# A change to a kernel

A Trainium2 kernel in Tile. Each change is traced through the code before it is run; then its result is given, and at the end why.

## The inputs

The reference program's inputs, by name, type and shape:

~~~text
x: float32 [128, 64, 512]
itok_B_1_198: int32 [128]
L0_cond_weights: float32 [200, 64, 64]
L0_ffn_W1: float32 [2048, 512]
L0_ffn_b1: float32 [2048]
L0_ffn_W2: float32 [512, 2048]
L0_ffn_b2: float32 [512]
~~~

## The kernel

This version passes the check below. Parts that the changes do not touch are left out, as marked.

~~~python
from contextlib import ExitStack
import concourse.bass as bass
import concourse.tile as tile
from concourse import bass_isa, mybir
from concourse._compat import with_exitstack
from concourse.masks import make_identity
F32 = mybir.dt.float32
BF16 = mybir.dt.bfloat16
F32R = mybir.dt.float32r
F8 = mybir.dt.float8e4
I8 = mybir.dt.int8
I32 = mybir.dt.int32
AF = mybir.ActivationFunctionType
ALU = mybir.AluOpType
AX = mybir.AxisListType
PSUM = bass.MemoryType.PSUM
P = 128
THRESHOLD = 0.05
QMAX = 7.0
EPS = 1e-8
class InOrder:
    def __init__(self, tc, engine):
        self._tc, self._engine = tc, engine
    def __getattr__(self, name):
        make = getattr(self._engine, name)
        return lambda *args, **kw: self._tc.keep_in_program_order(make(*args, **kw))
# ... lines 27 to 38 left out
):
    nc = tc.nc
    pe, act, dve, pool, sp = (
        InOrder(tc, e) for e in (nc.tensor, nc.scalar, nc.vector, nc.gpsimd, nc.sync)
    )
    B, C, T = x.shape
    S, _, D = weights.shape
    H = W1.shape[0]
    assert 2 * C == P and 2 * D == P and W1.shape[1] == T and C == D
    NT = T // P
    NH = H // P
    PAIRS = 4
    BLK = PAIRS * P
    NB = B // (2 * PAIRS)
    NG = 4
    GH = NH // NG
    WCH = GH * T
    LAG = 2
    SEVEN = range(2, 13)
    HALF = BLK // 2
    const = ctx.enter_context(tc.tile_pool(name="const", bufs=1))
    big = ctx.enter_context(tc.tile_pool(name="big", bufs=20))
    gather = ctx.enter_context(tc.tile_pool(name="gather", bufs=PAIRS))
    half = ctx.enter_context(tc.tile_pool(name="half", bufs=10))
    ps_c = ctx.enter_context(tc.tile_pool(name="ps_c", bufs=2, space=PSUM))
    ps_h = ctx.enter_context(tc.tile_pool(name="ps_h", bufs=2, space=PSUM))
    ps_y = ctx.enter_context(tc.tile_pool(name="ps_y", bufs=1, space=PSUM))
    x_blk = x.rearrange("(n j p) c t -> n (p c) j t", j=PAIRS, p=2)
    out_blk = out.rearrange("(n j p) c t -> n (p c) j t", j=PAIRS, p=2)
    def pair_of_pairs(h):
        return slice(h * PAIRS // 2, (h + 1) * PAIRS // 2)
    def load_x(n):
        xt = big.tile([P, PAIRS, T], F32, tag="big", name=f"xt_{n}")
        for h in range(2):
            js = pair_of_pairs(h)
            sp.dma_start(out=xt[:, js, :], in_=x_blk[n][:, js, :])
        return [xt[:, pair_of_pairs(h), :] for h in range(2)]
    def half_x(n, h):
        xt = half.tile([P, PAIRS // 2, T], F32, tag="half", name=f"xt_{n}_{h}")
        sp.dma_start(out=xt, in_=x_blk[n][:, pair_of_pairs(h), :])
        return xt
    def split_x(n):
        return [half_x(n, h) for h in range(2)]
    first = big.tile([P, 5, max(B, P)], F32, tag="big", name="first")
    cond_i = first[:, 0, :B].bitcast(I32)
    sp.dma_start(out=cond_i, in_=conditions.partition_broadcast(P))
    nat1, nat2 = [], []
    PIECES = [[slice(0, GH)], [slice(0, GH)], [slice(0, 2), slice(2, GH)]]
    PIECES.append([slice(0, 2), slice(2, 3), slice(3, GH)])
    for g in range(NG):
        w = big.tile([P, GH, T], F32, tag="big", name=f"nat1_{g}")
        rows1 = W1[g * GH * P : (g + 1) * GH * P, :].rearrange("(k p) t -> p k t", p=P)
        for ks in PIECES[g]:
            sp.dma_start(out=w[:, ks, :], in_=rows1[:, ks, :])
        nat1.append(w)
    x_next = load_x(0)
    b1n = first[:NH, 4, :P]
    sp.dma_start(out=b1n, in_=b1.rearrange("(k p) -> k p", p=P))
    for g in range(NG):
        w = big.tile([P, NT, GH * P], F32, tag="big", name=f"nat2_{g}")
        sp.dma_start(
            out=w,
            in_=W2[:, g * GH * P : (g + 1) * GH * P].rearrange("(i p) h -> p i h", p=P),
        )
        nat2.append(w)
    b2b = const.tile([P, T], F32)
    sp.dma_start(out=b2b, in_=b2.partition_broadcast(P))
    ident_b = const.tile([P, P], BF16)
    make_identity(nc, ident_b)
    ident_f = const.tile([P, P], F32)
    make_identity(nc, ident_f)
    ones_b = const.tile([P, P], BF16)
    pool.memset(ones_b, 1.0)
    ones_f = const.tile([P, P], F32)
    pool.memset(ones_f, 1.0)
    chan = const.tile([P, 1], I32)
    for h in range(2):
        pool.iota(chan[h * C : (h + 1) * C, :], pattern=[[0, 1]], base=0, channel_multiplier=1)
    chan_f = const.tile([P, 1], F32)
    dve.tensor_copy(chan_f, chan)
    rows = const.tile([P, B // 2], I32)
    cond_f = first[:, 1, :B]
    dve.tensor_copy(cond_f, cond_i)
    wrap = first[:, 2, :B]
    dve.tensor_scalar(wrap, cond_f, 0.0, float(S), ALU.is_lt, ALU.mult)
    dve.tensor_tensor(cond_f, cond_f, wrap, ALU.add)
    dve.tensor_scalar(cond_f, cond_f, 0.0, float(S - 1), ALU.max, ALU.min)
    cond_2 = cond_f.rearrange("p (j two) -> p j two", two=2)
    def half_of(h):
        return slice(h * C, (h + 1) * C)
    for h in range(2):
        dve.tensor_scalar(
            rows[half_of(h), :],
            cond_2[half_of(h), :, h],
            float(C),
            chan_f[half_of(h), :],
            ALU.mult,
            ALU.add,
        )
    table = weights.rearrange("s c d -> (s c) d")
    diag = const.tile([P, PAIRS, P], F32)
    pool.memset(diag, 0.0)
    def fetch(n, j):
        pair = n * PAIRS + j
        wg = gather.tile([P, D], F32, tag="wg", name=f"wg_{pair}")
        pool.indirect_dma_start(
            out=wg[:, :],
            out_offset=None,
            in_=table,
            in_offset=bass.IndirectOffsetOnAxis(ap=rows[:, pair : pair + 1], axis=0),
        )
        return wg
    def place(j, wg):
        for h in range(2):
            pool.tensor_copy(diag[half_of(h), j, h * D : (h + 1) * D], wg[half_of(h), :])
    def parts(n):
        return [big.tile([P, NT, BLK], F32R, tag="big", name=f"x{k}_{n}") for k in range(2)]
    def split(src, hi, lo, engine=dve):
        act.copy(hi, src)
        engine.tensor_tensor(lo, src, hi, ALU.subtract)
    def pair_of(xt, j):
        return xt[j // 2][:, j % 2, :]
    def mix(xp, j, pc):
        for c in range(NT):
            pe.matmul(
                out=pc[:, c, :],
                lhsT=xp[:, c * P : (c + 1) * P],
                rhs=diag[:, j, :],
                start=True,
                stop=True,
            )
    def condition(n, j, xp, two):
        pc = ps_c.tile([P, NT, P], F32, tag="pc", name=f"pc_{n}_{j}")
        mix(xp, j, pc)
        split(pc, *(t[:, :, j * P : (j + 1) * P] for t in two))
    w1t = big.tile([P, NH, NT, P], F8, tag="big", name="w1t")
    w1t_f = w1t.rearrange("p h c k -> p h (c k)")
    w2t = big.tile([P, NH, T], F8, tag="big", name="w2t")
    def spread(top1, out, wide_top):
        dve.tensor_copy(wide_top, top1.to_broadcast([P, P]))
        tops = ps_c.tile([P, P], F32, tag="pc", name=f"tops_{out.name}")
        pe.transpose(tops, wide_top, ident_f)
        return tops
    def thresholds(w, top, room):
        top1 = const.tile([P, 1], F32, name=f"top1_{w}")
        dve.tensor_reduce(top1, top, AX.X, ALU.max)
        delta = const.tile([P, 1], F32, name=f"delta_{w}")
        tops = spread(top1, delta, room)
        yield
        dve.tensor_reduce(delta, tops, AX.X, ALU.max)
        dve.tensor_scalar(delta, delta, THRESHOLD, None, ALU.mult)
        minus = const.tile([P, 1], F32, name=f"minus_{w}")
        dve.tensor_scalar(minus, delta, -1.0, None, ALU.mult)
        yield delta, minus
    def alpha_of(w, sums, count):
        dve.tensor_scalar(count, count, 1.0, None, ALU.max)
        dve.reciprocal(count, count)
        alpha = const.tile([P, 1], F32, name=f"alpha_{w}")
        dve.tensor_tensor(alpha, sums, count, ALU.mult)
        return alpha
    def turn(dst, src, name):
        pt = ps_c.tile([P, len(src), NT, P], BF16, tag="pc", name=f"pt_{name}")
        for i, tiles in enumerate(src):
            for c, t in enumerate(tiles):
                pe.transpose(pt[:, i, c, :], t, ident_b)
        return lambda engine, dst=dst, i=slice(0, len(src)): (
            engine.copy(dst, pt[:, i], saturate=False)
            if engine is act
            else engine.tensor_copy(dst, pt[:, i], saturate=False)
        )
    def turn1(g, i, sign):
        hc = g * GH + 2 * i
        return turn(
            w1t[:, hc : hc + 2],
            [
                [sign[:, (2 * i + k) * T + c * P :][:, :P] for c in range(NT)]
                for k in range(2)
            ],
            f"1_{g}_{i}",
        )
    def turn2(g, i, sign):
        hc = g * GH + 2 * i
        return turn(
            w2t[:, hc : hc + 2].rearrange("p k (c d) -> p k c d", c=NT),
            [
                [sign[:, c * GH * P + (2 * i + k) * P :][:, :P] for c in range(NT)]
                for k in range(2)
            ],
            f"2_{g}_{i}",
        )
    def flat(w):
        return w.rearrange("p a b -> p (a b)")
    signs = [big.tile([P, 2, WCH], BF16, tag="big", name=f"signs_{i}") for i in range(2)]
    junk = big.tile([P, 2, WCH], BF16, tag="big", name="junk")
    above, above_last = junk[:, 0, :], junk[:, 1, :]
    top_1 = const.tile([P, sum(map(len, PIECES))], F32)
    sums1 = const.tile([P, NG], F32)
    def sign1(g):
        act.activation(signs[g // 2][:, g % 2, :], flat(nat1[g]), AF.Sign)
    def abs1(g):
        if g == NG - 1:
            mags.append(big.tile([P, GH, T], F32, tag="big", name="mag"))
        else:
            mags.append(nat1[g])
        act.activation(flat(mags[g]), flat(nat1[g]), AF.Abs)
    mags = []
    idle = ps_h.tile([P, T], F32, tag="ph", name="idle")
    pool.memset(above[:, :T], 1.0)
    for _ in range(52):
        pe.matmul(out=idle, lhsT=ones_b, rhs=above[:, :T], start=True, stop=True)
    at = 0
    for g in range(NG):
        for ks in PIECES[g]:
            dve.tensor_reduce(
                top_1[:, at : at + 1],
# ... lines 254 to 259 left out
        if g < NG - 1:
            sign1(g)
            abs1(g)
    fetched = [fetch(0, j) for j in range(PAIRS)]
    for j in range(PAIRS):
        place(j, fetched[j])
    fetched = [fetch(1, j) for j in range(PAIRS)]
    two_next = parts(0)
    pcs = []
    def mix0(j):
        pc = ps_y.tile([P, NT, P], F32, tag=f"py{j}", name=f"pc_0_{j}")
        mix(pair_of(x_next, j), j, pc)
        pcs.append(pc)
    def hi0(j):
        act.copy(two_next[0][:, :, j * P : (j + 1) * P], pcs[j])
    def lo0(j):
        part = slice(j * P, (j + 1) * P)
        dve.tensor_tensor(
            two_next[1][:, :, part], pcs[j], two_next[0][:, :, part], ALU.subtract
        )
    find = thresholds("w1", top_1, first[:, 3, :P])
    next(find)
    delta1, minus1 = next(find)
    mix0(0)
    mix0(1)
    hi0(0)
    hi0(1)
    tern1 = {}
    def mask1(g, part=slice(0, WCH)):
        if g not in tern1:
            tern1[g] = big.tile([P, 2, WCH], BF16, tag="big", name=f"tern1_{g}")
        dve.tensor_scalar(
            tern1[g][:, 0, part], flat(mags[g])[:, part], delta1, None, ALU.is_gt
        )
    def signed1(g, part=slice(0, WCH)):
        both = tern1[g]
        dve.tensor_tensor(
            both[:, 1, part], both[:, 0, part], signs[g // 2][:, g % 2, part], ALU.mult
        )
    def count1(g, number, first, final):
        for i in range(WCH // T):
            pe.matmul(
                out=number,
                lhsT=ones_b,
                rhs=tern1[g][:, 0, i * T : (i + 1) * T],
                start=(first and i == 0),
                stop=(final and i == WCH // T - 1),
            )
    def above1(g):
        act.activation(
            above, flat(mags[g]), AF.Relu, bias=minus1, accum_out=sums1[:, g : g + 1]
        )
    parts1 = slice(0, WCH // 2), slice(WCH // 2, WCH)
    mask1(0, parts1[0])
    signed1(0, parts1[0])
    turned = turn1(0, 0, tern1[0][:, 1, :])
    lo0(0)
    lo0(1)
    mix0(2)
    mix0(3)
    pb = ps_c.tile([P, NH], F32, tag="pc", name="pb")
    pe.transpose(pb, b1n, ident_f[:NH, :NH])
    b1t = const.tile([P, NH], F32)
    wf1 = [half.tile([P, 2, NT, P], F32R, tag="half", name=f"wf1_{i}") for i in range(2)]
    w1f = [wf1[i // 2][:, i % 2] for i in range(4)]
    turned(act, w1f[0], 0)
    hi0(2)
    hi0(3)
    turned(act)
    sign1(3)
    lo0(2)
    lo0(3)
    mask1(0, parts1[1])
    signed1(0, parts1[1])
    dve.tensor_copy(b1t, pb)
    cond = {0: two_next}
    hidden = {}
    wide1 = {(0, 0): w1f[0]}
# ... lines 338 to 340 left out
    ymax = const.tile([P, NB + 1, PAIRS], F32)
    alpha = {}
    def widen1(n, hc):
        w = w1f[hc % 4] if n == 0 else w1f[hc % 2]
        pool.tensor_copy(w, w1t[:, hc])
        wide1[n, hc] = w
    def widen2(n, hc):
        if n == 0 and hc < NH - LAG:
            w = w2f[hc % 4]
        elif n == NB - 1 and hc == NH - 1:
            w = flat(w1f[0])
        else:
            w = w2f[hc % 2]
        pool.tensor_copy(w, w2t[:, hc])
        wide2[n, hc] = w
    def layer1(n, hc, ph, pieces=1):
        w = wide1.pop((n, hc))
        for i in range(pieces):
            part = slice(i * BLK // pieces, (i + 1) * BLK // pieces)
            for c in range(NT):
                for k in range(2):
                    pe.matmul(
                        out=ph[:, part],
                        lhsT=w[:, c, :],
                        rhs=cond[n][k][:, c, part],
                        start=(c == 0 and k == 0),
                        stop=(c == NT - 1 and k == 1),
                    )
    def bend(n, hc, ph, two, hf, engine=dve):
        act.activation(hf, ph, AF.Gelu, bias=b1t[:, hc : hc + 1], scale=alpha[1])
        if engine is None:
            act.copy(two[0], hf)
            open_low[n, hc] = lambda: dve.tensor_tensor(two[1], hf, two[0], ALU.subtract)
        else:
            split(hf, *two, engine)
        hidden[n, hc] = two
    open_low = {}
    def low(n, hc):
        open_low.pop((n, hc), lambda: None)()
    def layer2(n, hc, js=range(PAIRS)):
        two = hidden[n, hc]
        w = wide2[n, hc]
        if n not in ypsum:
            ypsum[n] = [
                ps_y.tile([P, T], F32, tag=f"py{j}", name=f"py{j}_{n}") for j in range(PAIRS)
            ]
        for j in js:
            for k in range(2):
                pe.matmul(
                    out=ypsum[n][j],
                    lhsT=two[k][:, j * P : (j + 1) * P],
                    rhs=w,
                    start=(hc == 0 and k == 0),
                    stop=(hc == NH - 1 and k == 1),
                )
    def result(n, j):
        if j == 0:
            ys.append(big.tile([P, PAIRS, T], F32, tag="big", name=f"y{n}"))
        dve.scalar_tensor_tensor(
            ys[n][:, j, :], ypsum[n][j], alpha[2], b2b, ALU.mult, ALU.add
        )
    def largest(n, j):
        dve.tensor_reduce(
            ymax[:, n, j : j + 1], ys[n][:, j, :], AX.X, ALU.max, apply_absolute_value=True
        )
    waiting = {}
    pairs0 = {}
    rings = [half.tile([P, 2, BLK], F32, tag="half", name=f"ring_{i}") for i in range(2)]
    ring = [rings[i // 2][:, i % 2, :] for i in range(4)]
    def early(hc):
        slot = (hc + 1) % 5
        if slot < 2:
            ph = ps_h.tile([P, BLK], F32, tag="ph", name=f"ph_0_{hc}")
        else:
            ph = ps_y.tile([P, BLK], F32, tag=f"py{slot - 2}", name=f"ph_0_{hc}")
        layer1(0, hc, ph, 2 if hc == 0 else 1)
        waiting[hc] = ph
    def early_bend(hc):
        if hc % 2 == 0:
            pairs0[hc // 2] = big.tile([P, 2, 2, BLK], F32R, tag="big", name=f"h_{hc}")
        h = pairs0[hc // 2]
        bend(
            0,
            hc,
            waiting.pop(hc),
            [h[:, hc % 2, k, :] for k in range(2)],
            ring[hc % 4],
            pool if hc in (0, 2, 4, 6, 8, 12, 14) else dve,
        )
    def alpha_1():
        total = ps_c.tile([P, NG], F32, tag="pc", name="total1")
        pe.matmul(out=total, lhsT=ones_f, rhs=sums1, start=True, stop=True)
        count = const.tile([P, 1], F32, name="count1")
        dve.tensor_reduce(count, number, AX.X, ALU.add)
        count_last = const.tile([P, 1], F32, name="count1_last")
        dve.tensor_reduce(count_last, number_last, AX.X, ALU.add)
        kept = const.tile([P, 1], F32, name="kept1")
        dve.tensor_reduce(kept, total, AX.X, ALU.add)
        dve.scalar_tensor_tensor(kept, count, delta1, kept, ALU.mult, ALU.add)
        dve.tensor_tensor(count, count, count_last, ALU.add)
        alpha[1] = alpha_of("w1", kept, count)
    top_2 = const.tile([P, NG], F32)
    delta = []
    signs2 = {}
    sums2 = const.tile([P, 2, NG], F32)
    def largest2(g):
        dve.tensor_reduce(
            top_2[:, g : g + 1], flat(nat2[g]), AX.X, ALU.max, apply_absolute_value=True
        )
    def signed2(g):
        delta2, minus2 = delta
        both = big.tile([P, 2, WCH], BF16, tag="big", name=f"tern2_{g}")
        signs2[g] = both
        dve.tensor_scalar(both[:, 0, :], flat(nat2[g]), minus2, None, ALU.is_lt)
        yield
        dve.scalar_tensor_tensor(
            both[:, 1, :], flat(nat2[g]), delta2, both[:, 0, :], ALU.is_gt, ALU.subtract
        )
        yield
    def sum2(g):
        both = signs2[g]
        act.activation(
            both[:, 0, :], both[:, 1, :], AF.Square, accum_out=sums2[:, 1, g : g + 1]
        )
        dve.tensor_tensor_reduce(
            out=flat(nat2[g]),
            in0=flat(nat2[g]),
            in1=both[:, 1, :],
            scale=1.0,
            scalar=0.0,
            op0=ALU.mult,
            op1=ALU.add,
            accum_out=sums2[:, 0, g : g + 1],
        )
    def alpha_2():
        total = ps_c.tile([P, 2, NG], F32, tag="pc", name="total2")
        pe.matmul(
            out=total.rearrange("p a g -> p (a g)"),
            lhsT=ones_f,
            rhs=sums2.rearrange("p a g -> p (a g)"),
            start=True,
            stop=True,
        )
        both = const.tile([P, 2], F32, name="both2")
        dve.tensor_reduce(both, total, AX.X, ALU.add)
        alpha[2] = alpha_of("w2", both[:, 0:1], both[:, 1:2])
    widen1(0, 1)
    early(0)
    mask1(1)
    turned = turn1(0, 1, tern1[0][:, 1, :])
    turned(act)
    widen1(0, 2)
    number = ps_y.tile([P, T], F32, tag="py3", name="number")
    count1(0, number, True, False)
    signed1(1)
    abs1(3)
    mask1(2)
    above1(0)
    above1(1)
    early(1)
    turned = turn1(1, 0, tern1[1][:, 1, :])
    count1(1, number, False, False)
    widen1(0, 3)
    mask1(3)
    turned(act)
    above1(2)
    early(2)
    widen1(0, 4)
    dve.tensor_tensor_reduce(
        out=above_last,
        in0=flat(mags[3]),
        in1=tern1[3][:, 0, :],
        scale=1.0,
        scalar=0.0,
        op0=ALU.mult,
        op1=ALU.add,
        accum_out=sums1[:, 3:4],
    )
    turned = turn1(1, 1, tern1[1][:, 1, :])
    count1(2, number, False, True)
    number_last = ps_c.tile([P, T], F32, tag="pc", name="number_last")
    count1(3, number_last, True, True)
    early(3)
    turned(dve)
    widen1(0, 5)
    for j in range(PAIRS):
        place(j, fetched[j])
    alpha_1()
    signed1(2)
    early(4)
    largest2(0)
    early_bend(0)
    x_next = load_x(1)
    two_next = parts(1)
    wf2 = [half.tile([P, 2, T], F32R, tag="half", name=f"wf2_{i}") for i in range(2)]
    w2f = [wf2[i // 2][:, i % 2, :] for i in range(4)]
    find = thresholds("w2", top_2, above.bitcast(F32)[:, :P])
    made = {}
    puts = {}
    def put(key):
        puts.pop(key)(act)
    def ahead(hc):
        if hc in (6, 7):
            puts[hc] = turn1(2, hc - 6, tern1[2][:, 1, :])
        if hc in (10, 11):
            puts[hc] = turn1(3, hc - 10, tern1[3][:, 1, :])
        if hc == 14:
            puts["2a"] = turn2(0, 0, signs2[0][:, 1, :])
        if hc == 15:
            puts["2b"] = turn2(0, 1, signs2[0][:, 1, :])
    def behind(hc):
        if hc in (6, 8, 10, 11):
            put({8: 7}.get(hc, hc))
        if hc in (5, 6, 8):
            largest2({5: 1, 6: 2, 8: 3}[hc])
        if hc == 7:
            signed1(3)
        if hc == 10:
            next(find)
            delta.extend(next(find))
            made[0] = signed2(0)
            next(made[0])
        if hc == 11:
            next(made[0])
        if hc == 14:
            put("2a")
        if hc == 15:
            widen2(0, 0)
    for hc in range(5, NH):
        ahead(hc)
        early(hc)
        if hc + 1 < NH:
            widen1(0, hc + 1)
        early_bend(hc - 4)
        behind(hc)
    widen2(0, 1)
    made[1] = signed2(1)
    next(made[1])
    early_bend(NH - 4)
    early_bend(NH - 3)
    put("2b")
    next(made[1])
    early_bend(NH - 2)
    early_bend(NH - 1)
    for hc in range(NH - LAG):
        if hc + 2 < NH - LAG:
            widen2(0, hc + 2)
        layer2(0, hc)
        g, i = divmod(hc, GH)
        if g + 1 < NG and i in (1, 2):
            turn2(g + 1, i - 1, signs2[g + 1][:, 1, :])(act)
        if g + 2 < NG:
            if i == 0:
                made[g + 2] = signed2(g + 2)
            if i in (0, 2):
                next(made[g + 2])
        if hc in (1, 3, 5, 7):
            condition(1, hc // 2, pair_of(x_next, hc // 2), two_next)
        if 8 <= hc < 8 + NG:
            sum2(hc - 8)
    cond[1] = two_next
    x_next, two_next, fetched = [], [], []
    hf = ring
    widen1(1, 0)
    widen2(0, NH - LAG)
    w1p = w1t_f.rearrange("p (k two) m -> p k two m", two=2)
    a11, a12 = w1p[:, :, 0, : 2 * P], w1p[:, :, 0, 2 * P :]
    a21, a22 = w1p[:, :, 1, : 2 * P], w1p[:, :, 1, 2 * P :]
    extra = {}
    def combine():
        w1s = big.tile([P, NH // 2, 4, 2 * P], F8, tag="big", name="w1s")
        extra["w1s"] = w1s
        s1, s2, s4, s3 = (w1s[:, :, i, :] for i in range(4))
        for out, in0, in1, op in (
            (s1, a21, a22, ALU.add),
            (s2, s1, a11, ALU.subtract),
            (s4, a12, s2, ALU.subtract),
            (s3, a11, a21, ALU.subtract),
        ):
            dve.tensor_tensor(out, in0, in1, op, saturate=False)
            yield
    def groups(k):
        w1s = extra["w1s"]
        return (
            ((0, 0, T, w1t_f[:, 2 * k]),),
            ((1, 0, T // 2, w1s[:, k, 0]), (1, T // 2, T, w1t_f[:, 2 * k + 1, T // 2 :])),
            ((2, 0, T, flat(w1s[:, k, 1:3])),),
            ((3, 0, T // 2, w1s[:, k, 3]),),
        )
    def widen7(k, g):
        for i, lo, hi, src in groups(k)[g]:
            pool.tensor_copy(flat(w1f[i])[:, lo:hi], src)
    def parts7(n):
        return (
            big.tile([P, 2, NT, HALF], F32R, tag="big", name=f"xb_{n}"),
            [big.tile([P, 4, 2, HALF], F32R, tag="big", name=f"xt{k}_{n}") for k in range(2)],
            half.tile([P, 2, 2, HALF], F32R, tag="half", name=f"xl_{n}"),
        )
    def condition7(n, j, xp, two):
        xb, xts, xl = two
        cols = slice(j * C, (j + 1) * C)
        pc = ps_c.tile([P, NT, P], F32, tag="pc", name=f"pc_{n}_{j}")
# ... lines 643 to 657 left out
    def quarter_x(n, j):
        sp.dma_start(out=extra["x"][:, j % 2, :], in_=x_blk[n][:, j, :])
    def product(out, w, b, first):
        for c in range(2):
            for k in range(2):
                pe.matmul(
                    out=out,
                    lhsT=w[:, c, :],
                    rhs=b[k][:, c, :],
                    start=(first and c == 0 and k == 0),
                    stop=(c == 1 and k == 1),
                    skip_group_check=True,
                )
    def seven(n, k, behind, second):
# ... lines 672 to 679 left out
        def tokens(t):
            return t.rearrange("p (j h d) -> p h j d", j=PAIRS, h=2)
        def turned(t):
            return t.rearrange("p (j d) -> p j d", j=PAIRS)
        def bend7(i, h):
            two = half.tile([P, 2, BLK], F32R, tag="half", name=f"h_{n}_{2 * k + i}")
            bend(n, 2 * k + i, h, [two[:, q, :] for q in range(2)], h, None)
# ... lines 687 to 715 left out
        behind(5)
        return lambda: bend7(1, hb)
    steps = [(n, hc) for n in range(NB) for hc in range(NH)]
    again = []
    dying = [flat(t).bitcast(F32).rearrange("p (j t) -> p j t", j=PAIRS) for t in (w1t_f, w2t)]
    def lend(t, n, hc):
        if n == NB - 1 and hc % (NH // PAIRS) == NH // PAIRS - 1:
            j = hc // (NH // PAIRS)
            sp.dma_start(out=dying[t][:, j, :], in_=x_blk[3 + t][:, j, :])
    def eight(s):
        n, hc = steps[s]
# ... lines 727 to 736 left out
        if n + 1 < NB:
            if hc == 0:
                if n + 1 == SEVEN[0]:
                    extra["x"] = half.tile([P, 2, T], F32, tag="half", name="x_quarters")
# ... lines 741 to 753 left out
        ph = ps_h.tile([P, BLK], F32, tag="ph", name=f"ph_{n}_{hc}")
        layer1(n, hc, ph)
        two = half.tile([P, 2, BLK], F32R, tag="half", name=f"h_{n}_{hc}")
# ... lines 757 to 784 left out
    def pair(n, k, finish):
# ... lines 786 to 788 left out
        before = steps[s - 2], steps[s - 1]
        def second(i):
            layer2(*before[i // PAIRS], [i % PAIRS])
        def results(js):
            if before[1][1] == NH - 1:
                for j in js:
                    result(n - 1, j)
        def behind(i):
            if i == 0:
                finish()
                widen2(*before[1])
                if k == 0:
                    two_next.append(parts7(n + 1) if n + 1 in SEVEN else parts(n + 1))
            if i == 1:
                low(*before[1])
                if leaves:
                    widen1(n + 1, 0)
                else:
                    widen7(ahead, 1)
                    widen7(ahead, 0)
                if k < PAIRS:
                    fetched.append(fetch(n + 1, k))
                if 2 <= k < 2 + PAIRS:
                    place(k - 2, fetched[PAIRS * (n - 1) + k - 2])
            if i == 2:
                if parting:
                    parting.pop()()
                if k == 1:
                    quarter_x(n + 1, 0)
                    quarter_x(n + 1, 1)
                if k in (4, 5):
                    quarter_x(n + 1, k - 2)
                widen2(*steps[s])
                if not leaves:
                    widen7(ahead, 2)
            if i == 3:
                results(range(2))
            if i == 4:
                if not leaves:
                    widen7(ahead, 3)
                if 3 <= k < 3 + PAIRS:
                    xp = extra["x"][:, (k - 3) % 2, :]
                    if n + 1 in SEVEN:
                        parting.append(condition7(n + 1, k - 3, xp, two_next[-1]))
                    else:
                        condition(n + 1, k - 3, xp, two_next[-1])
                    cond[n + 1] = two_next[-1]
                if k in (1, 2):
                    for j in (2 * k - 2, 2 * k - 1):
                        largest(n - 1, j)
            if i == 5:
                results(range(2, PAIRS))
# ... lines 841 to 844 left out
    while s < len(steps):
        n, hc = steps[s]
        if n in SEVEN:
            if s == SEVEN[0] * NH:
                extra["xy"] = [ps_h.tile([P, BLK], F32, tag="ph", name=f"xy_{i}") for i in range(2)]
                extra["z"] = ps_c.tile([P, BLK], F32, tag="pc", name="z")
# ... lines 851 to 863 left out
    for _ in range(2):
# ... lines 865 to 869 left out
        for hc in range(NH - 1 - LAG, NH):
# ... lines 871 to 876 left out
    ymax1 = const.tile([P, 1], F32)
# ... lines 878 to 880 left out
    scale = const.tile([P, 1], F32, name="scale")
# ... lines 882 to 884 left out
    inverse = const.tile([P, 1], F32)
# ... lines 886 to 888 left out
    AHEAD = len(xs)
# ... lines 890 to 909 left out
_INS = [
# ... lines 911 to 918 left out
def kernel(**inputs):
    import numpy as np
    import concourse.bacc as bacc
    from concourse.bass_utils import run_bass_kernel_spmd
    nc = bacc.Bacc("TRN2", target_bir_lowering=False, num_devices=1)
    arrays, args = {}, []
    for name in _INS:
        a = np.ascontiguousarray(inputs[name])
        arrays[f"in_{name}"] = a
        args.append(
            nc.dram_tensor(
                f"in_{name}", a.shape, mybir.dt.from_np(a.dtype), kind="ExternalInput"
            ).ap()
        )
    shape = inputs["x"].shape
    args.append(nc.dram_tensor("out_0", shape, F32, kind="ExternalOutput").ap())
    with tile.TileContext(nc) as tc:
        tile_cond_ternary_ffn(tc, *args)
    r = run_bass_kernel_spmd(nc, [arrays], core_ids=[0])
    return r.results[0]["out_0"]
~~~

## The check

Each version is built for the chip and then run in the instruction-level simulator with its race detector on. The run must end, and the outputs must be finite and agree with the reference within bounds. A version can fail by a data race, a semaphore race, a deadlock, NaN or inf, wrong values, a read of memory that it has not written, or a refusal by the build. The simulator fills memory that was never written with NaN and refuses most reads of bytes that still belong to an earlier tile. Tile gives a tile its slot at its first write; tiles of one tag take their slots in the order in which the code first writes them, while other ready work may be reordered; a deadlock over slots is found when the kernel is built.

## Change 1, to the kernel above

~~~diff
--- before.py
+++ after.py
@@ -43,10 +43,9 @@
     )
     B, C, T = x.shape
     S, _, D = weights.shape
-    H = W1.shape[0]
-    assert 2 * C == P and 2 * D == P and W1.shape[1] == T and C == D
     NT = T // P
-    NH = H // P
+    NH = W1.shape[1]
+    assert 2 * C == P and 2 * D == P and C == D and W1.shape == (P, NH, NT, P)
     PAIRS = 4
     BLK = PAIRS * P
     NB = B // (2 * PAIRS)
@@ -79,62 +78,49 @@
         return xt
     def split_x(n):
         return [half_x(n, h) for h in range(2)]
-    first = big.tile([P, 5, max(B, P)], F32, tag="big", name="first")
-    cond_i = first[:, 0, :B].bitcast(I32)
-    sp.dma_start(out=cond_i, in_=conditions.partition_broadcast(P))
+    first = big.tile([P, 4, P], F32, tag="big", name="first")
+    cond_i, cond_f, wrap = (first[:, i, : B // 2] for i in range(3))
+    cond_i = cond_i.bitcast(I32)
+    act.dma_start(out=cond_i, in_=conditions)
     nat1, nat2 = [], []
     PIECES = [[slice(0, GH)], [slice(0, GH)], [slice(0, 2), slice(2, GH)]]
     PIECES.append([slice(0, 2), slice(2, 3), slice(3, GH)])
+    W1f = W1.rearrange("p k c h -> p k (c h)")
     for g in range(NG):
         w = big.tile([P, GH, T], F32, tag="big", name=f"nat1_{g}")
-        rows1 = W1[g * GH * P : (g + 1) * GH * P, :].rearrange("(k p) t -> p k t", p=P)
         for ks in PIECES[g]:
-            sp.dma_start(out=w[:, ks, :], in_=rows1[:, ks, :])
+            sp.dma_start(out=w[:, ks, :], in_=W1f[:, g * GH :, :][:, ks, :])
         nat1.append(w)
     x_next = load_x(0)
-    b1n = first[:NH, 4, :P]
-    sp.dma_start(out=b1n, in_=b1.rearrange("(k p) -> k p", p=P))
+    b1t = const.tile([P, NH], F32)
+    sp.dma_start(out=b1t, in_=b1)
     for g in range(NG):
-        w = big.tile([P, NT, GH * P], F32, tag="big", name=f"nat2_{g}")
-        sp.dma_start(
-            out=w,
-            in_=W2[:, g * GH * P : (g + 1) * GH * P].rearrange("(i p) h -> p i h", p=P),
-        )
+        w = big.tile([P, GH, T], F32, tag="big", name=f"nat2_{g}")
+        sp.dma_start(out=w, in_=W2[:, g * GH : (g + 1) * GH, :])
         nat2.append(w)
     b2b = const.tile([P, T], F32)
     sp.dma_start(out=b2b, in_=b2.partition_broadcast(P))
-    ident_b = const.tile([P, P], BF16)
-    make_identity(nc, ident_b)
+    ones_b = const.tile([P, P], BF16)
+    pool.memset(ones_b, 1.0)
     ident_f = const.tile([P, P], F32)
     make_identity(nc, ident_f)
-    ones_b = const.tile([P, P], BF16)
-    pool.memset(ones_b, 1.0)
     ones_f = const.tile([P, P], F32)
     pool.memset(ones_f, 1.0)
+    unused = const.tile([P, 1], F32)
+    act.activation(unused, ones_f[:, :1], AF.Gelu)
     chan = const.tile([P, 1], I32)
     for h in range(2):
         pool.iota(chan[h * C : (h + 1) * C, :], pattern=[[0, 1]], base=0, channel_multiplier=1)
     chan_f = const.tile([P, 1], F32)
     dve.tensor_copy(chan_f, chan)
     rows = const.tile([P, B // 2], I32)
-    cond_f = first[:, 1, :B]
     dve.tensor_copy(cond_f, cond_i)
-    wrap = first[:, 2, :B]
     dve.tensor_scalar(wrap, cond_f, 0.0, float(S), ALU.is_lt, ALU.mult)
     dve.tensor_tensor(cond_f, cond_f, wrap, ALU.add)
     dve.tensor_scalar(cond_f, cond_f, 0.0, float(S - 1), ALU.max, ALU.min)
-    cond_2 = cond_f.rearrange("p (j two) -> p j two", two=2)
+    dve.tensor_scalar(rows, cond_f, float(C), chan_f, ALU.mult, ALU.add)
     def half_of(h):
         return slice(h * C, (h + 1) * C)
-    for h in range(2):
-        dve.tensor_scalar(
-            rows[half_of(h), :],
-            cond_2[half_of(h), :, h],
-            float(C),
-            chan_f[half_of(h), :],
-            ALU.mult,
-            ALU.add,
-        )
     table = weights.rearrange("s c d -> (s c) d")
     diag = const.tile([P, PAIRS, P], F32)
     pool.memset(diag, 0.0)
@@ -171,9 +157,6 @@
         pc = ps_c.tile([P, NT, P], F32, tag="pc", name=f"pc_{n}_{j}")
         mix(xp, j, pc)
         split(pc, *(t[:, :, j * P : (j + 1) * P] for t in two))
-    w1t = big.tile([P, NH, NT, P], F8, tag="big", name="w1t")
-    w1t_f = w1t.rearrange("p h c k -> p h (c k)")
-    w2t = big.tile([P, NH, T], F8, tag="big", name="w2t")
     def spread(top1, out, wide_top):
         dve.tensor_copy(wide_top, top1.to_broadcast([P, P]))
         tops = ps_c.tile([P, P], F32, tag="pc", name=f"tops_{out.name}")
@@ -196,45 +179,19 @@
         alpha = const.tile([P, 1], F32, name=f"alpha_{w}")
         dve.tensor_tensor(alpha, sums, count, ALU.mult)
         return alpha
-    def turn(dst, src, name):
-        pt = ps_c.tile([P, len(src), NT, P], BF16, tag="pc", name=f"pt_{name}")
-        for i, tiles in enumerate(src):
-            for c, t in enumerate(tiles):
-                pe.transpose(pt[:, i, c, :], t, ident_b)
-        return lambda engine, dst=dst, i=slice(0, len(src)): (
-            engine.copy(dst, pt[:, i], saturate=False)
-            if engine is act
-            else engine.tensor_copy(dst, pt[:, i], saturate=False)
-        )
-    def turn1(g, i, sign):
-        hc = g * GH + 2 * i
-        return turn(
-            w1t[:, hc : hc + 2],
-            [
-                [sign[:, (2 * i + k) * T + c * P :][:, :P] for c in range(NT)]
-                for k in range(2)
-            ],
-            f"1_{g}_{i}",
-        )
-    def turn2(g, i, sign):
-        hc = g * GH + 2 * i
-        return turn(
-            w2t[:, hc : hc + 2].rearrange("p k (c d) -> p k c d", c=NT),
-            [
-                [sign[:, c * GH * P + (2 * i + k) * P :][:, :P] for c in range(NT)]
-                for k in range(2)
-            ],
-            f"2_{g}_{i}",
-        )
     def flat(w):
         return w.rearrange("p a b -> p (a b)")
     signs = [big.tile([P, 2, WCH], BF16, tag="big", name=f"signs_{i}") for i in range(2)]
+    masks = [big.tile([P, 2, WCH], BF16, tag="big", name=f"masks_{i}") for i in range(2)]
+    terns = [big.tile([P, 2, WCH], BF16, tag="big", name=f"terns_{i}") for i in range(2)]
     junk = big.tile([P, 2, WCH], BF16, tag="big", name="junk")
     above, above_last = junk[:, 0, :], junk[:, 1, :]
     top_1 = const.tile([P, sum(map(len, PIECES))], F32)
     sums1 = const.tile([P, NG], F32)
+    def group1(tiles, g):
+        return tiles[g // 2][:, g % 2, :]
     def sign1(g):
-        act.activation(signs[g // 2][:, g % 2, :], flat(nat1[g]), AF.Sign)
+        act.activation(group1(signs, g), flat(nat1[g]), AF.Sign)
     def abs1(g):
         if g == NG - 1:
             mags.append(big.tile([P, GH, T], F32, tag="big", name="mag"))
@@ -244,7 +201,7 @@
     mags = []
     idle = ps_h.tile([P, T], F32, tag="ph", name="idle")
     pool.memset(above[:, :T], 1.0)
-    for _ in range(52):
+    for _ in range(54):
         pe.matmul(out=idle, lhsT=ones_b, rhs=above[:, :T], start=True, stop=True)
     at = 0
     for g in range(NG):
@@ -263,7 +220,6 @@
     fetched = [fetch(0, j) for j in range(PAIRS)]
     for j in range(PAIRS):
         place(j, fetched[j])
-    fetched = [fetch(1, j) for j in range(PAIRS)]
     two_next = parts(0)
     pcs = []
     def mix0(j):
@@ -280,28 +236,27 @@
     find = thresholds("w1", top_1, first[:, 3, :P])
     next(find)
     delta1, minus1 = next(find)
-    mix0(0)
-    mix0(1)
+    for j in range(PAIRS):
+        mix0(j)
     hi0(0)
     hi0(1)
-    tern1 = {}
     def mask1(g, part=slice(0, WCH)):
-        if g not in tern1:
-            tern1[g] = big.tile([P, 2, WCH], BF16, tag="big", name=f"tern1_{g}")
         dve.tensor_scalar(
-            tern1[g][:, 0, part], flat(mags[g])[:, part], delta1, None, ALU.is_gt
+            group1(masks, g)[:, part], flat(mags[g])[:, part], delta1, None, ALU.is_gt
         )
     def signed1(g, part=slice(0, WCH)):
-        both = tern1[g]
         dve.tensor_tensor(
-            both[:, 1, part], both[:, 0, part], signs[g // 2][:, g % 2, part], ALU.mult
+            group1(terns, g)[:, part],
+            group1(masks, g)[:, part],
+            group1(signs, g)[:, part],
+            ALU.mult,
         )
     def count1(g, number, first, final):
         for i in range(WCH // T):
             pe.matmul(
                 out=number,
                 lhsT=ones_b,
-                rhs=tern1[g][:, 0, i * T : (i + 1) * T],
+                rhs=group1(masks, g)[:, i * T : (i + 1) * T],
                 start=(first and i == 0),
                 stop=(final and i == WCH // T - 1),
             )
@@ -310,39 +265,24 @@
             above, flat(mags[g]), AF.Relu, bias=minus1, accum_out=sums1[:, g : g + 1]
         )
     parts1 = slice(0, WCH // 2), slice(WCH // 2, WCH)
-    mask1(0, parts1[0])
-    signed1(0, parts1[0])
-    turned = turn1(0, 0, tern1[0][:, 1, :])
-    lo0(0)
-    lo0(1)
-    mix0(2)
-    mix0(3)
-    pb = ps_c.tile([P, NH], F32, tag="pc", name="pb")
-    pe.transpose(pb, b1n, ident_f[:NH, :NH])
-    b1t = const.tile([P, NH], F32)
     wf1 = [half.tile([P, 2, NT, P], F32R, tag="half", name=f"wf1_{i}") for i in range(2)]
     w1f = [wf1[i // 2][:, i % 2] for i in range(4)]
-    turned(act, w1f[0], 0)
-    hi0(2)
-    hi0(3)
-    turned(act)
-    sign1(3)
-    lo0(2)
-    lo0(3)
-    mask1(0, parts1[1])
-    signed1(0, parts1[1])
-    dve.tensor_copy(b1t, pb)
     cond = {0: two_next}
     hidden = {}
-    wide1 = {(0, 0): w1f[0]}
+    wide1 = {}
     wide2 = {}
     ypsum = {}
     ys = []
     ymax = const.tile([P, NB + 1, PAIRS], F32)
     alpha = {}
     def widen1(n, hc):
-        w = w1f[hc % 4] if n == 0 else w1f[hc % 2]
-        pool.tensor_copy(w, w1t[:, hc])
+        if n == 0:
+            w = w1f[hc % 4]
+            g, i = divmod(hc, GH)
+            pool.tensor_copy(flat(w), group1(terns, g)[:, i * T : (i + 1) * T])
+        else:
+            w = w1f[hc % 2]
+            pool.tensor_copy(flat(w), w1t[:, hc])
         wide1[n, hc] = w
     def widen2(n, hc):
         if n == 0 and hc < NH - LAG:
@@ -351,13 +291,19 @@
             w = flat(w1f[0])
         else:
             w = w2f[hc % 2]
-        pool.tensor_copy(w, w2t[:, hc])
+        if n == 0 and hc < NH - LAG:
+            g, i = divmod(hc, GH)
+            pool.tensor_copy(w, group1(terns2, g)[:, i * T : (i + 1) * T])
+        else:
+            pool.tensor_copy(w, w2t[:, hc])
         wide2[n, hc] = w
-    def layer1(n, hc, ph, pieces=1):
+    def layer1(n, hc, ph, pieces=1, between=None):
         w = wide1.pop((n, hc))
         for i in range(pieces):
             part = slice(i * BLK // pieces, (i + 1) * BLK // pieces)
             for c in range(NT):
+                if between is not None and c == NT // 2:
+                    between()
                 for k in range(2):
                     pe.matmul(
                         out=ph[:, part],
@@ -405,33 +351,28 @@
         )
     waiting = {}
     pairs0 = {}
-    rings = [half.tile([P, 2, BLK], F32, tag="half", name=f"ring_{i}") for i in range(2)]
-    ring = [rings[i // 2][:, i % 2, :] for i in range(4)]
-    def early(hc):
+    rings = [half.tile([P, 2, BLK], F32, tag="half", name=f"ring_{i}") for i in range(6)]
+    ring = [t[:, i, :] for t in rings for i in range(2)]
+    def early(hc, between=None):
         slot = (hc + 1) % 5
         if slot < 2:
             ph = ps_h.tile([P, BLK], F32, tag="ph", name=f"ph_0_{hc}")
         else:
             ph = ps_y.tile([P, BLK], F32, tag=f"py{slot - 2}", name=f"ph_0_{hc}")
-        layer1(0, hc, ph, 2 if hc == 0 else 1)
+        layer1(0, hc, ph, 2 if hc == 0 else 1, between)
         waiting[hc] = ph
     def early_bend(hc):
         if hc % 2 == 0:
             pairs0[hc // 2] = big.tile([P, 2, 2, BLK], F32R, tag="big", name=f"h_{hc}")
-        h = pairs0[hc // 2]
-        bend(
-            0,
-            hc,
-            waiting.pop(hc),
-            [h[:, hc % 2, k, :] for k in range(2)],
-            ring[hc % 4],
-            pool if hc in (0, 2, 4, 6, 8, 12, 14) else dve,
-        )
+        two = [pairs0[hc // 2][:, hc % 2, k, :] for k in range(2)]
+        on_pool = hc % 2 == 0 and hc < NH - 2
+        bend(0, hc, waiting.pop(hc), two, ring[hc % len(ring)], pool if on_pool else None)
     def alpha_1():
+        count = const.tile([P, 1], F32, name="count1")
+        dve.tensor_reduce(count, number, AX.X, ALU.add)
+        yield
         total = ps_c.tile([P, NG], F32, tag="pc", name="total1")
         pe.matmul(out=total, lhsT=ones_f, rhs=sums1, start=True, stop=True)
-        count = const.tile([P, 1], F32, name="count1")
-        dve.tensor_reduce(count, number, AX.X, ALU.add)
         count_last = const.tile([P, 1], F32, name="count1_last")
         dve.tensor_reduce(count_last, number_last, AX.X, ALU.add)
         kept = const.tile([P, 1], F32, name="kept1")
@@ -441,31 +382,32 @@
         alpha[1] = alpha_of("w1", kept, count)
     top_2 = const.tile([P, NG], F32)
     delta = []
-    signs2 = {}
     sums2 = const.tile([P, 2, NG], F32)
+    terns2 = []
+    def group2(g):
+        return group1(terns2, g)
     def largest2(g):
         dve.tensor_reduce(
             top_2[:, g : g + 1], flat(nat2[g]), AX.X, ALU.max, apply_absolute_value=True
         )
     def signed2(g):
         delta2, minus2 = delta
-        both = big.tile([P, 2, WCH], BF16, tag="big", name=f"tern2_{g}")
-        signs2[g] = both
-        dve.tensor_scalar(both[:, 0, :], flat(nat2[g]), minus2, None, ALU.is_lt)
-        yield
+        below = junk[:, g % 2, :]
+        if g % 2 == 0:
+            terns2.append(big.tile([P, 2, WCH], BF16, tag="big", name=f"terns2_{g}"))
+        dve.tensor_scalar(below, flat(nat2[g]), minus2, None, ALU.is_lt)
         dve.scalar_tensor_tensor(
-            both[:, 1, :], flat(nat2[g]), delta2, both[:, 0, :], ALU.is_gt, ALU.subtract
-        )
-        yield
+            group2(g), flat(nat2[g]), delta2, below, ALU.is_gt, ALU.subtract
+        )
+    def count2(g):
+        act.activation(
+            junk[:, g % 2, :], group2(g), AF.Square, accum_out=sums2[:, 1, g : g + 1]
+        )
     def sum2(g):
-        both = signs2[g]
-        act.activation(
-            both[:, 0, :], both[:, 1, :], AF.Square, accum_out=sums2[:, 1, g : g + 1]
-        )
         dve.tensor_tensor_reduce(
             out=flat(nat2[g]),
             in0=flat(nat2[g]),
-            in1=both[:, 1, :],
+            in1=group2(g),
             scale=1.0,
             scalar=0.0,
             op0=ALU.mult,
@@ -484,126 +426,130 @@
         both = const.tile([P, 2], F32, name="both2")
         dve.tensor_reduce(both, total, AX.X, ALU.add)
         alpha[2] = alpha_of("w2", both[:, 0:1], both[:, 1:2])
+    fetched = [fetch(1, 0)]
+    mask1(0, parts1[0])
+    signed1(0, parts1[0])
+    widen1(0, 0)
     widen1(0, 1)
+    lo0(0)
+    lo0(1)
+    hi0(2)
+    hi0(3)
+    lo0(2)
+    lo0(3)
+    fetched += [fetch(1, 1)]
     early(0)
-    mask1(1)
-    turned = turn1(0, 1, tern1[0][:, 1, :])
-    turned(act)
+    early(1)
+    mask1(0, parts1[1])
+    signed1(0, parts1[1])
     widen1(0, 2)
+    widen1(0, 3)
+    fetched += [fetch(1, j) for j in range(2, PAIRS)]
+    abs1(3)
+    for g in range(NG - 1):
+        above1(g)
+    sign1(3)
     number = ps_y.tile([P, T], F32, tag="py3", name="number")
     count1(0, number, True, False)
+    mask1(1)
     signed1(1)
-    abs1(3)
+    widen1(0, 4)
     mask1(2)
-    above1(0)
-    above1(1)
-    early(1)
-    turned = turn1(1, 0, tern1[1][:, 1, :])
+    mask1(3)
+    early(2)
     count1(1, number, False, False)
-    widen1(0, 3)
-    mask1(3)
-    turned(act)
-    above1(2)
-    early(2)
-    widen1(0, 4)
+    count1(2, number, False, True)
+    number_last = ps_c.tile([P, T], F32, tag="pc", name="number_last")
+    count1(3, number_last, True, True)
     dve.tensor_tensor_reduce(
         out=above_last,
         in0=flat(mags[3]),
-        in1=tern1[3][:, 0, :],
+        in1=group1(masks, 3),
         scale=1.0,
         scalar=0.0,
         op0=ALU.mult,
         op1=ALU.add,
         accum_out=sums1[:, 3:4],
     )
-    turned = turn1(1, 1, tern1[1][:, 1, :])
-    count1(2, number, False, True)
-    number_last = ps_c.tile([P, T], F32, tag="pc", name="number_last")
-    count1(3, number_last, True, True)
-    early(3)
-    turned(dve)
-    widen1(0, 5)
+    find = alpha_1()
+    next(find)
+    early(3, lambda: next(find, None))
     for j in range(PAIRS):
         place(j, fetched[j])
-    alpha_1()
     signed1(2)
+    widen1(0, 5)
     early(4)
-    largest2(0)
     early_bend(0)
-    x_next = load_x(1)
-    two_next = parts(1)
+    widen1(0, 6)
     wf2 = [half.tile([P, 2, T], F32R, tag="half", name=f"wf2_{i}") for i in range(2)]
     w2f = [wf2[i // 2][:, i % 2, :] for i in range(4)]
     find = thresholds("w2", top_2, above.bitcast(F32)[:, :P])
-    made = {}
-    puts = {}
-    def put(key):
-        puts.pop(key)(act)
     def ahead(hc):
-        if hc in (6, 7):
-            puts[hc] = turn1(2, hc - 6, tern1[2][:, 1, :])
-        if hc in (10, 11):
-            puts[hc] = turn1(3, hc - 10, tern1[3][:, 1, :])
+        if hc == 11:
+            next(find)
+    def behind(hc):
+        if 5 <= hc < 5 + NG:
+            largest2(hc - 5)
+        if hc == 9:
+            signed1(3)
+        if hc == 11:
+            delta.extend(next(find))
+            signed2(0)
+        if hc == 12:
+            low(0, 1)
+            low(0, 3)
+            signed2(1)
         if hc == 14:
-            puts["2a"] = turn2(0, 0, signs2[0][:, 1, :])
+            widen2(0, 0)
         if hc == 15:
-            puts["2b"] = turn2(0, 1, signs2[0][:, 1, :])
-    def behind(hc):
-        if hc in (6, 8, 10, 11):
-            put({8: 7}.get(hc, hc))
-        if hc in (5, 6, 8):
-            largest2({5: 1, 6: 2, 8: 3}[hc])
-        if hc == 7:
-            signed1(3)
-        if hc == 10:
-            next(find)
-            delta.extend(next(find))
-            made[0] = signed2(0)
-            next(made[0])
-        if hc == 11:
-            next(made[0])
-        if hc == 14:
-            put("2a")
-        if hc == 15:
-            widen2(0, 0)
+            widen2(0, 1)
     for hc in range(5, NH):
         ahead(hc)
         early(hc)
-        if hc + 1 < NH:
-            widen1(0, hc + 1)
+        if hc + 2 < NH:
+            widen1(0, hc + 2)
         early_bend(hc - 4)
         behind(hc)
-    widen2(0, 1)
-    made[1] = signed2(1)
-    next(made[1])
-    early_bend(NH - 4)
-    early_bend(NH - 3)
-    put("2b")
-    next(made[1])
-    early_bend(NH - 2)
-    early_bend(NH - 1)
+    for hc in range(NH - 4, NH):
+        early_bend(hc)
+    for hc in (5, 7, 9, 11):
+        low(0, hc)
+    w1t = big.tile([P, NH, T], F8, tag="big", name="w1t")
+    x_next = load_x(1)
+    def kept(t, g, tiles):
+        act.copy(flat(t[:, g * GH : (g + 1) * GH]), group1(tiles, g), saturate=False)
     for hc in range(NH - LAG):
         if hc + 2 < NH - LAG:
             widen2(0, hc + 2)
         layer2(0, hc)
-        g, i = divmod(hc, GH)
-        if g + 1 < NG and i in (1, 2):
-            turn2(g + 1, i - 1, signs2[g + 1][:, 1, :])(act)
-        if g + 2 < NG:
-            if i == 0:
-                made[g + 2] = signed2(g + 2)
-            if i in (0, 2):
-                next(made[g + 2])
-        if hc in (1, 3, 5, 7):
-            condition(1, hc // 2, pair_of(x_next, hc // 2), two_next)
-        if 8 <= hc < 8 + NG:
-            sum2(hc - 8)
+        if hc == 0:
+            signed2(2)
+        if hc == 1:
+            for i in (13, 14, 15):
+                low(0, i)
+        if hc < NG:
+            kept(w1t, hc, terns)
+        if hc == 3:
+            signed2(3)
+        if hc == 4:
+            two_next = parts(1)
+            w2t = big.tile([P, NH, T], F8, tag="big", name="w2t")
+        if 4 <= hc < 4 + 2 * NG:
+            g = (hc - 4) // 2
+            if hc % 2 == 0:
+                count2(g)
+            else:
+                kept(w2t, g, terns2)
+        if hc in (5, 7, 9, 11):
+            j = (hc - 5) // 2
+            condition(1, j, pair_of(x_next, j), two_next)
+            sum2(j)
     cond[1] = two_next
     x_next, two_next, fetched = [], [], []
-    hf = ring
+    hf = ring[:2]
     widen1(1, 0)
     widen2(0, NH - LAG)
-    w1p = w1t_f.rearrange("p (k two) m -> p k two m", two=2)
+    w1p = w1t.rearrange("p (k two) m -> p k two m", two=2)
     a11, a12 = w1p[:, :, 0, : 2 * P], w1p[:, :, 0, 2 * P :]
     a21, a22 = w1p[:, :, 1, : 2 * P], w1p[:, :, 1, 2 * P :]
     extra = {}
@@ -622,8 +568,8 @@
     def groups(k):
         w1s = extra["w1s"]
         return (
-            ((0, 0, T, w1t_f[:, 2 * k]),),
-            ((1, 0, T // 2, w1s[:, k, 0]), (1, T // 2, T, w1t_f[:, 2 * k + 1, T // 2 :])),
+            ((0, 0, T, w1t[:, 2 * k]),),
+            ((1, 0, T // 2, w1s[:, k, 0]), (1, T // 2, T, w1t[:, 2 * k + 1, T // 2 :])),
             ((2, 0, T, flat(w1s[:, k, 1:3])),),
             ((3, 0, T // 2, w1s[:, k, 3]),),
         )
@@ -717,7 +663,7 @@
         return lambda: bend7(1, hb)
     steps = [(n, hc) for n in range(NB) for hc in range(NH)]
     again = []
-    dying = [flat(t).bitcast(F32).rearrange("p (j t) -> p j t", j=PAIRS) for t in (w1t_f, w2t)]
+    dying = [flat(t).bitcast(F32).rearrange("p (j t) -> p j t", j=PAIRS) for t in (w1t, w2t)]
     def lend(t, n, hc):
         if n == NB - 1 and hc % (NH // PAIRS) == NH // PAIRS - 1:
             j = hc // (NH // PAIRS)
@@ -916,6 +862,12 @@
     "L0_ffn_W2",
     "L0_ffn_b2",
 ]
+LAID_OUT = {
+    "itok_B_1_198": lambda a: a.reshape(-1, 2).T.repeat(P // 2, axis=0),
+    "L0_ffn_W1": lambda a: a.reshape(-1, P, a.shape[1] // P, P).transpose(3, 0, 2, 1),
+    "L0_ffn_b1": lambda a: a.reshape(-1, P).T,
+    "L0_ffn_W2": lambda a: a.reshape(a.shape[0], -1, P).transpose(2, 1, 0),
+}
 def kernel(**inputs):
     import numpy as np
     import concourse.bacc as bacc
@@ -923,7 +875,7 @@
     nc = bacc.Bacc("TRN2", target_bir_lowering=False, num_devices=1)
     arrays, args = {}, []
     for name in _INS:
-        a = np.ascontiguousarray(inputs[name])
+        a = np.ascontiguousarray(LAID_OUT.get(name, np.asarray)(np.asarray(inputs[name])))
         arrays[f"in_{name}"] = a
         args.append(
             nc.dram_tensor(
~~~

### Trace

1. Hunks in order.
- Shapes: `NH = W1.shape[1]`; W1 arrives as [P, NH, NT, P].
- Loads: `first` shrinks to [P,4,P]; `cond_i` loads on the ACT queue; nat1, nat2 and `b1t` load directly; `ident_b` goes; `unused` Gelu added; `rows` in one instruction.
- `w1t`, `w2t` creation moves later; `turn*` removed; `masks`, `terns` added (tag big); 54 idle matmuls.
- `fetch(1, j)` moves; all four `mix0` (py0..py3) come together.
- `mask1`, `signed1`, `count1`, `widen1`, `widen2` use the new tiles; `layer1` gains `between`.
- `rings` grows from 2 to 6 tiles (tag half); `early_bend` defers the low parts; `alpha_1` becomes a generator.
- `signed2`, `count2` use `junk`; `terns2` added (big).
- Schedule of block 0 reordered; `hf = ring[:2]`; `w1t_f` renamed; host layouts `LAID_OUT`.

2. Sizes. `SEVEN = range(2, 13)` and `hc == 15` give NH = 16, GH = 4. A ps_y tile [P, T] fp32 fits one bank, so T = 512, NT = 4, WCH = 2048, BLK = 512. A big slot is 8 KiB and a half slot 4 KiB. The new big tiles are 2·2048·2 B = 8 KiB and `w1t` is 16·512 B = 8 KiB, so slot sizes are unchanged. `first[:, i, :B//2]` needs B ≤ 256; for NB near 16, B = 128 fits.

3. Host layouts. W1 [H,T] becomes [hc, h, c, tk], then transpose(3,0,2,1) gives [tk, hc, c, h]: partition is time, as `lhsT=w[:, c, :]` needs. W2 [T,H] becomes [h, hc, t], the `rhs` of `layer2`. b1 becomes [h, hc]. Conditions become [2, B/2], each row repeated 64 times, so partitions 0–63 hold the even batch and 64–127 the odd one. This matches `x_blk` with `(p c)` and `chan`. All four agree.

4. `rows`: in0 `cond_f` and pointer `chan_f` both start at partition 0. The `cond_i` DMA is int32 to int32 with no cast, legal on ACT. `unused` reads `ones_f` after its memset.

5. Deferred lows. Does every `two[1]` get written before `layer2` reads it? `on_pool` holds for hc 0,2,…,12. Deferred: 1,3,5,7,9,11,13,14,15. `low(0,1)` and `low(0,3)` run at hc = 12, 5/7/9/11 after the last bends, 13/14/15 at layer-2 trip 1. All nine are covered before their `layer2`.

6. Ring reuse with 12 slots: is `hf` overwritten before its low is traced? Bends 12..15 reuse ring[0..3]. Bend 0 and bend 2 split at once on pool. `low(0,1)` and `low(0,3)` are traced in `behind(12)`, before `for hc in range(NH - 4, NH): early_bend(hc)`. Ring[1] and ring[3] are therefore read before they are rewritten. `hf = ring[:2]` is rewritten only after lows 13–15 are traced.

7. Producers before widens. `widen1(0,hc+2)` reads terns group (hc+2)//4. Group 2 is first read at hc = 6, after `signed1(2)`. Group 3 is first read at hc = 10, after `signed1(3)` in `behind(9)`. Slot `w1f[(hc+2)%4]` was last read by `early(hc-2)`; `widen1(0,4)` into w1f[0] follows `early(0)`, and `widen1(0,5)` follows `early(1)`. For `widen2`, group 2 is first read at trip 6 after `signed2(2)` at trip 0, and group 3 at trip 10 after trip 3. `kept(w2t, 3)` at trip 11 precedes `widen2(0,14)`. `signed2(0)` overwrites `junk[:,0]` after the transpose in `ahead(11)`.

8. `alpha_1`. `early(3, …)` has pieces = 1, so `between` fires once, at c = 2. The `total` matmul goes to a ps_c bank while ph_0_3 accumulates in py2, a different bank. `sums1` columns 0–2 come from `above1`, column 3 from the reduce, all traced earlier. `alpha[1]` is set before `early_bend(0)`. The later `def kept` does not touch the local `kept`.

9. PSUM slots. `early` uses ph (hc 0), py0, py1, py2, ph (hc 4). pc_0_0 is released by `lo0(0)` before `early(1)`. ph_0_4 takes the slot of `idle`; ph_0_5 needs ph_0_0, freed by `early_bend(0)`, traced before. `number` in py3 follows `lo0(3)`. Tag pc holds `number_last` and `total1`, 2 of 2, with `tops` already read. No cycle appears here.

10. Gather slots (4). `fetch(1,*)` follows `place(j, …)` of block 0 on pool. The second `place` waits on `mix0`, earlier on PE.

11. Half pool, 10 slots. wf1 takes 2, rings 6 and wf2 2: 10 of 10 in block 0, and no other half tile is written there. Rings 1–5 have their last reads in the lows, so five slots free; 5 remain held. `eight` uses `hf` in lines left out, and whether an index above 1 occurs cannot be read.

12. Big pool, 20 slots, in order of first write. `first`, nat1 ×4, xt_0 and nat2 ×4 make 10; junk, signs_0 and signs_1 make 13; x0_0 is 14. After `mix0` and `thresholds`, xt_0 and `first` free: 12. masks_0, terns_0, x1_0, mag and masks_1 make 17. nat1_0..2 free after `mask1` and `above1`, nat1_3 after `sign1(3)`. masks_1 is written at 17 at worst, so nothing blocks. After the counts and the reduce, mag and masks_0 free, signs_0 after `signed1(1)`.

13. Entering the hc loop: nat2 ×4, junk, x0, x1, terns_0, terns_1, signs_1, masks_1 = 11, plus h_0 = 12. h_2 (trip 6) 13, h_4 (trip 8) 14. `signed1(3)` frees two: 12. h_6 13, terns2_0 14, h_8 15, h_10 16; x0 and x1 free after `early(15)`: 14. h_12 and h_14 make 16. nat2 stays until `sum2`, terns until `kept`.

14. Layer-2 loop: xt_1 17, terns2_2 18, w1t 19 at trip 0. h_0 frees after trip 1, terns_0 after `kept(w1t,1)`: 17. After trip 3, h_2 and terns_1 free: 15. Trip 5 adds w2t and two parts tiles, 18, while h_4 and nat2_0 free. The peak up to here is 19 of 20, and every release depends only on instructions traced earlier.

15. New operand forms. `pool.tensor_copy` from BF16 SBUF to F32R has no PSUM operand and element-aligned offsets; the Trainium skill does not say more on this dtype pair. `act.copy` from BF16 to F8 copies −1, 0, 1 exactly, with `saturate=False` given. `count2(g)` writes `junk[:, g%2]` after `signed2` has read it, and `count2(0)` follows `signed2(2)` in trace order. `sum2(j)` overwrites nat2[j] after `signed2(j)`. `sums2` is complete by trip 11; the `alpha_2` call is in lines left out.

16. Weighing. No fault follows from the printed lines. The riskiest new access is the rewrite of ring[1] and ring[3] by bends 13 and 15, closed by `low(0, 1)` and `low(0, 3)` in `behind(12)`. Slot counts in block 0 peak at 19 of 20 and 10 of 10. The remaining doubts are the `hf` index in `eight` and a builder refusal of a new copy form. The forecast is a pass.

Verdict before the run: it passes the check (chance of passing: 74 in 100).

### Result

The version passed the check.

## Why change 1 passed

A near version read memory that it had not written, or went out of bounds:

~~~text
RuntimeError: Attempt to read data for sbuf tensor terns_1_133 (id: 31) accessed memory that's uninitialized
~~~

From that version to this one:

~~~diff
--- before.py
+++ after.py
@@ -292,5 +292,9 @@
         else:
             w = w2f[hc % 2]
-        pool.tensor_copy(w, w2t[:, hc])
+        if n == 0 and hc < NH - LAG:
+            g, i = divmod(hc, GH)
+            pool.tensor_copy(w, group1(terns2, g)[:, i * T : (i + 1) * T])
+        else:
+            pool.tensor_copy(w, w2t[:, hc])
         wide2[n, hc] = w
     def layer1(n, hc, ph, pieces=1, between=None):
@@ -380,7 +384,7 @@
     delta = []
     sums2 = const.tile([P, 2, NG], F32)
-    w2t = big.tile([P, NH, T], F8, tag="big", name="w2t")
+    terns2 = []
     def group2(g):
-        return flat(w2t[:, g * GH : (g + 1) * GH])
+        return group1(terns2, g)
     def largest2(g):
         dve.tensor_reduce(
@@ -390,7 +394,9 @@
         delta2, minus2 = delta
         below = junk[:, g % 2, :]
+        if g % 2 == 0:
+            terns2.append(big.tile([P, 2, WCH], BF16, tag="big", name=f"terns2_{g}"))
         dve.tensor_scalar(below, flat(nat2[g]), minus2, None, ALU.is_lt)
         dve.scalar_tensor_tensor(
-            group2(g), flat(nat2[g]), delta2, below, ALU.is_gt, ALU.subtract, saturate=False
+            group2(g), flat(nat2[g]), delta2, below, ALU.is_gt, ALU.subtract
         )
     def count2(g):
@@ -482,8 +488,9 @@
         if hc == 11:
             next(find)
-            signed1(3)
     def behind(hc):
         if 5 <= hc < 5 + NG:
             largest2(hc - 5)
+        if hc == 9:
+            signed1(3)
         if hc == 11:
             delta.extend(next(find))
@@ -510,5 +517,6 @@
     w1t = big.tile([P, NH, T], F8, tag="big", name="w1t")
     x_next = load_x(1)
-    two_next = parts(1)
+    def kept(t, g, tiles):
+        act.copy(flat(t[:, g * GH : (g + 1) * GH]), group1(tiles, g), saturate=False)
     for hc in range(NH - LAG):
         if hc + 2 < NH - LAG:
@@ -521,11 +529,16 @@
                 low(0, i)
         if hc < NG:
-            act.copy(
-                flat(w1t[:, hc * GH : (hc + 1) * GH]), group1(terns, hc), saturate=False
-            )
+            kept(w1t, hc, terns)
         if hc == 3:
             signed2(3)
-        if 4 <= hc < 4 + NG:
-            count2(hc - 4)
+        if hc == 4:
+            two_next = parts(1)
+            w2t = big.tile([P, NH, T], F8, tag="big", name="w2t")
+        if 4 <= hc < 4 + 2 * NG:
+            g = (hc - 4) // 2
+            if hc % 2 == 0:
+                count2(g)
+            else:
+                kept(w2t, g, terns2)
         if hc in (5, 7, 9, 11):
             j = (hc - 5) // 2
~~~

The tightest place is the block-0 weight prefetch. `widen1(0, hc + 2)` reads `group1(terns, g)` with `g, i = divmod(hc, GH)`. With GH = 4, taken from the constants, trip hc = 10 calls `widen1(0, 12)`. That call reads group 3, `terns[1][:, 1, :]`, the second half of `terns_1`, and only `signed1(3)` writes it.

The rule comes from the code: a read does not wait on a write traced after it. Here `if hc == 9: signed1(3)` in `behind` is traced one trip ahead of that read, so the Pool copy waits for the VectorE product.

In the near version `signed1(3)` stood in `ahead` under `hc == 11`, one trip after the read. `signed1(2)` had already given `terns_1` its slot, but the second half was unwritten, which matches "terns_1_133 … accessed memory that's uninitialized". The message names the tile and not the instruction, but in the printed code the `pool.tensor_copy` of `widen1(0, 12)` is the only read of `terns_1` traced before the write of its half. `widen1(0, 13)` follows `ahead(11)` and was covered. On a chip that copy would likely put stale bytes into the weights of chunk 12 (not run).

In the starting kernel, `signed1(3)` at `hc == 7` preceded `turn1(3, hc - 10, …)` at hc = 10.

The trace in hindsight. Step 7 decided it: "Group 3 is first read at hc = 10, after `signed1(3)` in `behind(9)`" is the order that the near version broke. The slot peaks of block 0 recount to 19 of 20 and at most 10 of 10. The half count of steps 11 and 16 is an upper bound: in traced order it is 9, since `wf2_1` is first written by `widen2(0, 2)`, after the lows 5, 7, 9 and 11 that free rings 2 to 5. Step 16 ranked the ring rewrite as riskiest, while the near version failed on `terns_1`.

Step 2 inferred NH, T and B from constants. Steps 11 and 15 rested on left-out lines (the `hf` index in `eight`, the `alpha_2` call). The pass settles both, and shows that the build accepts the BF16 to F32R Pool copy and the BF16 to F8 `act.copy`. It settles nothing about the chip.

To carry over. When a change deepens a prefetch (`hc + 1` to `hc + 2`) or moves a producer between loop trips, compute the first trip that reads each group and check that its writer is traced earlier. A tile whose first half is written may still have an unwritten second half.
